# A change to a kernel

A Trainium2 kernel in raw Bass for eight cores. Each change is traced through the code before it is run; then its result is given, and at the end why.

## The inputs

From the reference program:

~~~python
kernel_name = 'mk_macaron_d1_jaxref_r8_6ba0c9'
~~~

The reference program's inputs, by name, type and shape, before any split over the cores:

~~~text
L0_attn_x: float32 [8, 512, 128]
L0_attn_w_qkv: float32 [384, 128]
L0_attn_w_out: float32 [128, 128]
L0_ffn_cn_w1: float32 [128, 128]
L0_ffn_cn_b1: float32 [128]
L0_ffn_cn_w2: float32 [128, 64]
L0_ffn_cn_b2: float32 [64]
L0_ffn_cn_w3: float32 [64, 32]
L0_ffn_cn_b3: float32 [32]
L0_ffn_cn_w4: float32 [32, 1]
L0_ffn_cn_b4: float32 [1]
L0_ffn_gc_w1: float32 [128, 64]
L0_ffn_gc_b1: float32 [64]
L0_ffn_gc_w2: float32 [64, 32]
L0_ffn_gc_b2: float32 [32]
L0_ffn_gc_w3: float32 [32, 1]
L0_ffn_gc_b3: float32 [1]
L0_ffn_adaptive_range: float32 [1]
~~~

## The kernel

This version passes the check below. Parts that the changes do not touch are left out, as marked.

~~~python
from contextlib import ExitStack
import concourse.bass as bass
from concourse import mybir
P = 128
F32 = mybir.dt.float32
BF16 = mybir.dt.bfloat16
ALU = mybir.AluOpType
ACT = mybir.ActivationFunctionType
AX_X = mybir.AxisListType.X
S, D, H = 512, 128, 16
DH = D // H
T = S // P
HALF_T = T // 2
HS = S // 2
PAIRS = H // 2
CYCLES = 3
EPS = 1e-5
BASE_COUPLING = 0.1
GF_SHARE, TF_SHARE = 0.7, 0.3
SCALE = float(DH) ** -0.5
Q_PARTS = [0, 0, 0, 1, 2, 1]
K_PARTS = [2, 1, 0, 0, 0, 1]
TERMS = len(Q_PARTS)
HC = 64
MAX_COL = TERMS * DH
QUARTER = 4
QUARTERS = H // QUARTER
VC = 32
GROUP = P // VC
GROUPS = H // GROUP
SLOTS = 8
SIDE = QUARTER * QUARTERS * T * HC
BLOCK = 2 * T * 2 * DH
WARM = (9, 2, 1), 9, (2, 3, 2, 11), 6
START_WARM = 3, 4
CYCLE_WARM = 6, 3, 2, 3, 7
RING = 3
LAST = PAIRS - 1
POOL_SPLITS = range(3, LAST)
DVE_TURNS = {4: 7}
PV_TAKEN = {34: 0, 55: 1, 67: 2}
# ... lines 42 to 48 left out
STEP_LIST = dve_steps()
STEPS = len(STEP_LIST)
def last_step(p):
    return STEP_LIST.index(("max", p, T - 1))
# ... lines 53 to 58 left out
        order.append(("exp", h, mt))
    return order, {item: n for n, item in enumerate(order)}
SMALL = [("ident", 128), ("w1", 128), ("w1t", 128), ("rowsign", 1), ("ar", 1), ("gb3", 1), ("b1", 1), ("b2", 1), ("b3", 1),
         ("gb1", 1), ("gb2", 1), ("w2", 64), ("g1", 64), ("w3", 64), ("g2", 32), ("w4", 2), ("g3", 128), ("b1row", 128),
         ("sign", 128), ("half_sign", 128)]
FIRST_SMALL = 128 * 3 + 8
LARGE = [("wqk0", 128), ("wqk1", 128), ("wv", 128), ("wo", D), ("cos", BLOCK), ("sin", BLOCK)]
# ... lines 66 to 71 left out
def macaron_kernel(nc, x, small, large, out):
    with ExitStack() as ctx:
        def sb(name, shape, dt=F32):
            return ctx.enter_context(nc.sbuf_tensor(name, shape, dt))
        ps = ctx.enter_context(nc.psum_tensor("ps", [P, 8, 512], F32))
        CHAIN, ZU, GLOBAL, WARM_BANK = (0, 1), (2, 5), 4, 7
        QK_BANKS, V_BANK = (5, 6), 7
        RING_BANKS, PV_BANK, SCORE_BANK = (0, 7, 1), 6, 2
        DEN_BANKS, ON_BANKS, Y_BANKS, LATE_PV_BANK = (4, 5), (2, 3), (0, 1), 3
        ring, ring_at = ring_order()
        TURN_K, TURN_Q = 0, 1
# ... lines 83 to 85 left out
        def w(name, rows=P):
            return smalls[0:rows, sw[name]]
        def lg(name):
            return larges[:, lw[name]]
        xs = [sb(f"x{i}", [P, T, D]) for i in range(4)]
        xn = sb("xn", [P, T, D])
        tx, tw1, tw2 = sb("tx", [P, T, D]), sb("tw1", [P, T, D]), sb("tw2", [P, T, D])
        out1, out2, acc = sb("out1", [P, T, D]), sb("out2", [P, T, D]), sb("acc", [P, T, D])
        stats, mv = sb("stats", [P, T, 6]), sb("mv", [P, T, 2])
        var, rstd, minus_half = sb("var", [P, T]), sb("rstd", [P, T]), sb("minus_half", [P, T])
        xT = sb("xT", [P, 2, HS])
        z = [None] + [sb(f"z{i}", [P, T, D]) for i in (1, 2)]
        us, zb = sb("us", [P, T, D]), sb("zb", [P, T, D])
        h1, h2, h3 = sb("h1", [P, 2, HS]), sb("h2", [P, 2, P]), sb("h3", [65, 2, P])
        cc = sb("cc", [P, 3, 2, 2])
        gm, gh1, gh2, gth = sb("gm", [P, 2]), sb("gh1", [64, 1]), sb("gh2", [32, 1]), sb("gth", [P, 1])
        s0 = sb("s0", [P, HALF_T])
        gb3h, ar_tf, ar_gf = sb("gb3h", [P, 1]), sb("ar_tf", [P, 1]), sb("ar_gf", [P, 1])
        w1both = smalls[:, sw["w1"].start:sw["w1t"].stop]
        ident_bf = sb("ident_bf", [P, P], BF16)
        table_probe = sb("table_probe", [P, 2])
        qk = sb("qk", [P, QUARTERS - 1, 2, BLOCK])
        rope_a, rope_b, rope = (sb(f"rope{i}", [P, QUARTERS, 2, BLOCK]) for i in range(3))
# ... lines 109 to 120 left out
        def s(name):
            if name not in sems:
                sems[name] = ctx.enter_context(nc.semaphore(name))
            return sems[name]
        for name in ("x_in0 x_in1 small_in rest_in large_in half_ready warm_ready w1t_ready weights_ready vst_ready tok_ready "
                     "ident_ready gh1_ready gh1_done gh2_ready gh2_done gth_ready gth_done s0_done "
                     "qk_ready0 qk_ready1 qk_kept1 qk_kept2 v_ready v_done s_ready s_used ring_ready ring_used k_turned q_turned k_filled q_filled "
                     "pair_filled "
                     "pv_ready pv_used den_ready rden_done on_done onT_ready onT_done proj_ready y2_done "
# ... lines 130 to 134 left out
        for name in ("copied_parts", "dve_m_hi", "dve_m_parts", "pool_m_hi", "pool_m_parts"):
            s(name)
        for a in range(2):
            for name in ("ln_stats ln_mv ln_var ln_rstd xn_done xT_ready xT_done gm_done L1_ready h1_done L2_ready h2_done L3_ready "
                         "h3_done L4_ready th_done zu_ready zb_done us_done c_done z_done u_done out1_done out2_done state_mul "
                         "tx_done tw1_done tw2_done acc_done y_done").split():
                s(f"{name}{a}")
        x_dram = x.rearrange("(p t) d -> p t d", t=T)
        out_dram = out.rearrange("(p t) d -> p t d", t=T)
        tiles = lambda a: slice(HALF_T * a, HALF_T * a + HALF_T)
# ... lines 145 to 190 left out
        def _(sp):
            sp.dma_start(xs[0][:, tiles(0)], x_dram[:, tiles(0)]).then_inc(s("x_in0"), 16)
            sp.dma_start(smalls[:, 0:FIRST_SMALL], small[:, 0:FIRST_SMALL]).then_inc(s("small_in"), 16)
            sp.wait_ge(s("small_in"), 16)
            sp.dma_start(larges[:], large).then_inc(s("large_in"), 16)
            for a in range(2):
                sp.wait_ge(s(f"y_done{a}"), 2 * HALF_T)
                sp.dma_start(out_dram[:, tiles(a)], xs[3][:, tiles(a)]).then_inc(s("out_done"), 16)
            sp.wait_ge(s("out_done"), 32)
        @block.gpsimd
        def _(pool):
# ... lines 202 to 207 left out
            def twist(dst, src, a, done, signs):
                for c in range(2):
                    to, of = slice(64 * c, 64 * c + 64), slice(64 - 64 * c, 128 - 64 * c)
                    sign = signs[:, to].unsqueeze(1).to_broadcast([P, HALF_T, 64])
                    last = nc.gpsimd.tensor_tensor(dst[:, tiles(a), to], src[:, tiles(a), of], sign, ALU.mult)
                last.then_inc(s(f"{done}{a}"), 1)
# ... lines 214 to 222 left out
            def attention_constants():
                nc.gpsimd.memset(vst[:].rearrange("p t h c -> p (t h c)"), 0.0).then_inc(s("vst_ready"), 1)
                pool.wait_ge(s("vst_ready"), 1)
                nc.gpsimd.memset(vst[:].rearrange("p t h c -> p (t h) c")[:, :, DH:DH + 1], 1.0)\
                    .then_inc(s("vst_ready"), 1)
            def feed_forward(n):
                for a in (1, 0):
                    pool.wait_ge(s(f"xn_done{a}"), HALF_T * (2 * n + 1))
                for a in range(2):
                    twist(tx, xn, a, "tx_done", w("sign"))
                for a in range(2):
                    state(n, 0, a, out1, tx, xn, "out1_done")
                    pool.wait_ge(s(f"out1_done{a}"), n + 1)
                    twist(tw1, out1, a, "tw1_done", w("sign"))
                for a in range(2):
                    state(n, 1, a, out2, tw1, out1, "out2_done")
                    pool.wait_ge(s(f"out2_done{a}"), n + 1)
                    twist(tw2, out2, a, "tw2_done", w("half_sign"))
            attention_constants()
            pool.wait_ge(s("half_ready"), 1)
            for a in range(2):
                invert(0, a)
            pool.wait_ge(s("rest_in"), 16)
            feed_forward(0)
            for a in range(2):
# ... lines 248 to 277 left out
        def _(dve):
            def token_stats(call, a, src):
                for t in range(HALF_T * a, HALF_T * a + HALF_T):
                    last = nc.vector.bn_stats(stats[:, t], src[:, t])
                last.then_inc(s(f"ln_stats{a}"), 1)
            def aggregate(call, a):
                dve.wait_ge(s(f"ln_stats{a}"), call + 1)
                for t in range(HALF_T * a, HALF_T * a + HALF_T):
                    last = nc.vector.bn_aggr(mv[:, t], stats[:, t])
                last.then_inc(s(f"ln_mv{a}"), 1)
            def variance(call, a):
                dve.wait_ge(s(f"ln_mv{a}"), call + 1)
                nc.vector.tensor_scalar(var[:, tiles(a)], mv[:, tiles(a), 1], EPS, None, ALU.add)\
                    .then_inc(s(f"ln_var{a}"), 1)
            def moments(call, a, src):
                token_stats(call, a, src)
                aggregate(call, a)
                variance(call, a)
            def normalise(call, a, src):
                dve.wait_ge(s(f"ln_rstd{a}"), call + 1)
                for t in range(HALF_T * a, HALF_T * a + HALF_T):
                    nc.vector.tensor_scalar(xn[:, t], src[:, t], mv[:, t, 0:1], rstd[:, t:t + 1],
                                            ALU.subtract, ALU.mult).then_inc(s(f"xn_done{a}"), 1)
            def first_layer(a):
                return ps[:, ZU[a]:ZU[a] + HALF_T, 0:2 * D].rearrange("p t (e d) -> p t e d", e=2)
            def sum_tokens(n, a):
                dve.wait_ge(s(f"xT_done{a}"), 2 * n + 1)
                nc.vector.tensor_reduce(gm[:, a:a + 1], xT[:, a], AX_X, ALU.add).then_inc(s(f"gm_done{a}"), 1)
            def take_z(n, a):
                for k in range(HALF_T):
                    dve.wait_ge(s(f"zu_ready{a}"), HALF_T * n + k + 1)
                    last = nc.vector.tensor_tensor(zb[:, HALF_T * a + k], first_layer(a)[:, k, 0], w("b1row"), ALU.add)
                last.then_inc(s(f"zb_done{a}"), 1)
            def keep_u(n, a):
                nc.vector.tensor_copy(us[:, tiles(a)], first_layer(a)[:, :, 1]).then_inc(s(f"us_done{a}"), 1)
            def coupling(n, c, a):
                it = CYCLES * n + c
                dve.wait_ge(s(f"th_done{a}"), it + 1)
                nc.vector.scalar_tensor_tensor(cc[:, c, a], ps[:, CHAIN[a], HS:HS + HALF_T], ar_tf[:], s0[:], ALU.mult, ALU.add)\
                    .then_inc(s(f"c_done{a}"), 1)
                dve.wait_ge(s(f"c_done{a}"), it + 1)
            def next_z(n, c, a):
                if c == 0:
                    dve.wait_ge(s(f"zb_done{a}"), n + 1)
                else:
                    dve.wait_ge(s(f"u_done{a}"), n + 1)
                for k in range(HALF_T):
                    t = HALF_T * a + k
                    nc.vector.scalar_tensor_tensor(z[c + 1][:, t], first_layer(a)[:, k, 1], cc[:, c, a, k:k + 1],
                                                   (zb, z[1])[c][:, t], ALU.mult, ALU.add).then_inc(s(f"z_done{a}"), 1)
            def next_u(n, a):
                dve.wait_ge(s(f"us_done{a}"), n + 1)
                for k in range(HALF_T):
                    last = nc.vector.scalar_tensor_tensor(first_layer(a)[:, k, 1], first_layer(a)[:, k, 0], cc[:, 0, a, k:k + 1],
                                                          us[:, HALF_T * a + k], ALU.mult, ALU.subtract, reverse1=True)
                last.then_inc(s(f"u_done{a}"), 1)
            def add_second(n, a):
                dve.wait_ge(s(f"out2_done{a}"), n + 1)
                half = lambda v: v[:, tiles(a)].rearrange("p t d -> p (t d)")
                nc.vector.scalar_tensor_tensor(half(acc), half(out2), 0.5, half(xs[2 * n]), ALU.mult, ALU.add)\
                    .then_inc(s(f"acc_done{a}"), 1)
            def finish(n, a):
                dve.wait_ge(s(f"tw2_done{a}"), n + 1)
                dve.wait_ge(s(f"acc_done{a}"), n + 1)
                for k in range(HALF_T):
                    t = HALF_T * a + k
                    nc.vector.scalar_tensor_tensor(xs[2 * n + 1][:, t], tw2[:, t], cc[:, 2, a, k:k + 1], acc[:, t],
                                                   ALU.mult, ALU.add).then_inc(s(f"y_done{a}"), 1)
            def feed_forward(n):
                for a in range(2):
                    sum_tokens(n, a)
                if n == 0:
                    nc.vector.tensor_copy(ident_bf[:], w("ident")).then_inc(s("ident_ready"), 1)
                    dve.wait_ge(s("rest_in"), 16)
                take_z(n, 0)
                dve.wait_ge(s("gth_done"), n + 1)
                nc.vector.tensor_scalar(s0[:], gth[:].to_broadcast([P, HALF_T]), ar_gf[:], BASE_COUPLING, ALU.mult, ALU.add)\
                    .then_inc(s("s0_done"), 1)
                dve.wait_ge(s("s0_done"), n + 1)
                coupling(n, 0, 0)
                next_z(n, 0, 0)
                take_z(n, 1)
                coupling(n, 0, 1)
                next_z(n, 0, 1)
                for a in range(2):
                    keep_u(n, a)
                    next_u(n, a)
                for a in range(2):
                    coupling(n, 1, a)
                    next_z(n, 1, a)
                for a in range(2):
                    add_second(n, a)
                coupling(n, 2, 0)
                finish(n, 0)
                if n == 0:
                    dve.wait_ge(s("y_done0"), HALF_T)
                    token_stats(1, 0, xs[1])
                coupling(n, 2, 1)
                if n == 0:
                    aggregate(1, 0)
                finish(n, 1)
                if n == 0:
                    variance(1, 0)
                    dve.wait_ge(s("y_done1"), HALF_T)
                    moments(1, 1, xs[1])
# ... lines 383 to 387 left out
            for a in range(2):
                dve.wait_ge(s(f"x_in{a}"), 16)
                moments(0, a, xs[0])
            for a in range(2):
                normalise(0, a, xs[0])
            dve.wait_ge(s("small_in"), 16)
            nc.vector.tensor_scalar(w("w1t"), w("w1t"), w("rowsign"), None, ALU.mult).then_inc(s("w1t_ready"), 1)
            nc.vector.tensor_scalar(ar_tf[:], w("ar"), TF_SHARE, None, ALU.mult)
            nc.vector.tensor_scalar(ar_gf[:], w("ar"), GF_SHARE, None, ALU.mult)
            nc.vector.tensor_scalar(gb3h[:], w("gb3"), 0.5, None, ALU.mult).then_inc(s("weights_ready"), 1)
            dve.wait_ge(s("weights_ready"), 2)
            feed_forward(0)
# ... lines 400 to 439 left out
            def residual(a):
                dve.wait_ge(s("proj_ready"), a + 1)
                half = lambda v: v[:, tiles(a)].rearrange("p t d -> p (t d)")
                nc.vector.tensor_tensor(half(xs[2]), ps[:, Y_BANKS[a], 0:HS], half(xs[1]), ALU.add)\
                    .then_inc(s("y2_done"), 1)
            for g in range(GROUPS):
                for a in range(2):
                    divide(g, a)
            residual(0)
            dve.wait_ge(s("y2_done"), 1)
            token_stats(2, 0, xs[2])
            aggregate(2, 0)
            variance(2, 0)
            residual(1)
            dve.wait_ge(s("y2_done"), 2)
            token_stats(2, 1, xs[2])
            aggregate(2, 1)
            variance(2, 1)
            for a in range(2):
                normalise(2, a, xs[2])
            feed_forward(1)
        @block.scalar
        def _(act):
            act.dma_start(xs[0][:, tiles(1)], x_dram[:, tiles(1)]).then_inc(s("x_in1"), 16)
            act.dma_start(smalls[:, FIRST_SMALL:], small[:, FIRST_SMALL:]).then_inc(s("rest_in"), 16)
            def copy(dst, src):
                return nc.scalar.activation(dst, src, ACT.Copy)
            def chain(a, rows, n):
                return ps[0:rows, CHAIN[a], 0:n]
            def take_xT(call, a):
                act.wait_ge(s(f"xT_ready{a}"), call + 1)
                copy(xT[:, a], chain(a, P, HS)).then_inc(s(f"xT_done{a}"), 1)
            def gelu1(it, a):
                act.wait_ge(s(f"L1_ready{a}"), HALF_T * (it + 1))
                bias = {"bias": w("b1")} if it % CYCLES == 0 else {}
                nc.scalar.activation(h1[:, a], chain(a, P, HS), ACT.Gelu, **bias).then_inc(s(f"h1_done{a}"), 1)
            def gelu2(it, a):
                act.wait_ge(s(f"L2_ready{a}"), it + 1)
                nc.scalar.activation(h2[:, a], chain(a, P, P), ACT.Gelu, bias=w("b2")).then_inc(s(f"h2_done{a}"), 1)
            def gelu3(it, a):
                act.wait_ge(s(f"L3_ready{a}"), it + 1)
                nc.scalar.activation(h3[0:64, a], chain(a, 64, P), ACT.Gelu, bias=w("b3", 64)).then_inc(s(f"h3_done{a}"), 1)
            def tanh(it, a):
                act.wait_ge(s(f"L4_ready{a}"), it + 1)
                nc.scalar.activation(ps[:, CHAIN[a], HS:HS + HALF_T], chain(a, P, HALF_T), ACT.Tanh, scale=0.5).then_inc(s(f"th_done{a}"), 1)
            def global1(n):
                act.wait_ge(s("gh1_ready"), n + 1)
                nc.scalar.activation(gh1[:], ps[0:64, GLOBAL, 0:1], ACT.Gelu, bias=w("gb1", 64), scale=1.0 / S)\
                    .then_inc(s("gh1_done"), 1)
            def global2(n):
                act.wait_ge(s("gh2_ready"), n + 1)
                nc.scalar.activation(gh2[:], ps[0:32, GLOBAL, 0:1], ACT.Gelu, bias=w("gb2", 32)).then_inc(s("gh2_done"), 1)
            def global3(n):
                act.wait_ge(s("gth_ready"), n + 1)
                nc.scalar.activation(gth[:], ps[:, GLOBAL, 0:1], ACT.Tanh, bias=gb3h[:], scale=0.5)\
                    .then_inc(s("gth_done"), 1)
            def feed_forward(n):
                first = CYCLES * n
                for a in range(2):
                    take_xT(2 * n, a)
                if n == 0:
                    act.wait_ge(s("weights_ready"), 2)
                    act.wait_ge(s("small_in"), 16)
                for a in range(2):
                    gelu1(first, a)
                global1(n)
                gelu2(first, 0)
                if n:
                    global2(n)
                gelu2(first, 1)
                if n == 0:
                    global2(n)
                gelu3(first, 0)
                global3(n)
                tanh(first, 0)
                gelu3(first, 1)
                tanh(first, 1)
                for it in range(first + 1, first + CYCLES):
                    gelu1(it, 0)
                    gelu2(it, 0)
                    gelu1(it, 1)
                    gelu3(it, 0)
                    gelu2(it, 1)
                    tanh(it, 0)
                    gelu3(it, 1)
                    tanh(it, 1)
            act.wait_ge(s("half_ready"), 1)
            nc.scalar.activation(table_probe[:, 0:1], minus_half[:, 0:1], ACT.Gelu)
            feed_forward(0)
            nc.scalar.activation(table_probe[:, 0:1], minus_half[:, 0:1], ACT.Exp)
            for a in range(2):
                take_xT(1, a)
            halves = lambda v: v.rearrange("p (e n) -> p e n", e=2)
            act.wait_ge(s("first_part0"), 1)
            for e in range(2):
                last = copy(one_side(0, e, 2 * e + 1, 1, 2),
# ... lines 536 to 579 left out
        def _(pe):
            def keep_warm(count, columns=S, bank=WARM_BANK):
                for _ in range(count):
                    nc.tensor.matmul(ps[:, bank, 0:columns], warm[:, 0:P], warm[:, 0:columns], start=True, stop=True)
            def transpose_x(call, a):
                for k in range(HALF_T):
                    pe.wait_ge(s(f"xn_done{a}"), HALF_T * call + k + 1)
                    last = nc.tensor.transpose(ps[:, CHAIN[a], P * k:P * k + P], xn[:, HALF_T * a + k], w("ident"))
                last.then_inc(s(f"xT_ready{a}"), 1)
            def layer1(n, a):
                pe.wait_ge(s(f"xT_done{a}"), 2 * n + 1)
                nc.tensor.matmul(ps[:, CHAIN[a], 0:HS], w("w1"), xT[:, a], start=True, stop=True)\
                    .then_inc(s(f"L1_ready{a}"), HALF_T)
            def turn_z(n, c, a, k):
                pe.wait_ge(s(f"z_done{a}"), 2 * HALF_T * n + HALF_T * (c - 1) + k + 1)
                nc.tensor.transpose(ps[:, CHAIN[a], P * k:P * k + P], z[c][:, HALF_T * a + k], w("ident"))\
                    .then_inc(s(f"L1_ready{a}"), 1)
            def both(n, a, k):
                if k == 0:
                    pe.wait_ge(s("w1t_ready"), 1)
                nc.tensor.matmul(ps[:, ZU[a] + k, 0:2 * D], xT[:, a, P * k:P * k + P], w1both,
                                 start=True, stop=True)\
                    .then_inc(s(f"zu_ready{a}"), 1)
            def layer2(it, a):
                pe.wait_ge(s(f"h1_done{a}"), it + 1)
                for k in range(HALF_T):
                    last = nc.tensor.matmul(ps[64 * k:64 * k + 64, CHAIN[a], 0:P], w("w2"), h1[:, a, P * k:P * k + P],
                                            start=True, stop=True)
                last.then_inc(s(f"L2_ready{a}"), 1)
            def layer3(it, a):
                pe.wait_ge(s(f"h2_done{a}"), it + 1)
                nc.tensor.matmul(ps[0:64, CHAIN[a], 0:P], w("w3"), h2[:, a], start=True, stop=True)\
                    .then_inc(s(f"L3_ready{a}"), 1)
            def layer4(it, a):
                pe.wait_ge(s(f"h3_done{a}"), it + 1)
                nc.tensor.matmul(ps[:, CHAIN[a], 0:HALF_T], h3[:, a], w("w4", 65), start=True, stop=True)\
                    .then_inc(s(f"L4_ready{a}"), 1)
            def global1(n):
                for a in range(2):
                    pe.wait_ge(s(f"gm_done{a}"), n + 1)
                    last = nc.tensor.matmul(ps[0:64, GLOBAL, 0:1], w("g1"), gm[:, a:a + 1], start=(a == 0), stop=(a == 1))
                last.then_inc(s("gh1_ready"), 1)
            def global2(n):
                pe.wait_ge(s("gh1_done"), n + 1)
                nc.tensor.matmul(ps[0:32, GLOBAL, 0:1], w("g2", 64), gh1[:], start=True, stop=True)\
                    .then_inc(s("gh2_ready"), 1)
            def global3(n):
                pe.wait_ge(s("gh2_done"), n + 1)
                nc.tensor.matmul(ps[:, GLOBAL, 0:1], w("g3", 32), gh2[:], start=True, stop=True)\
                    .then_inc(s("gth_ready"), 1)
            def feed_forward(n):
                first = CYCLES * n
                transpose_x(2 * n, 0)
                if n:
                    keep_warm(START_WARM[0], P)
                transpose_x(2 * n, 1)
                if n:
                    keep_warm(START_WARM[1], P)
                for a in range(2):
                    layer1(n, a)
                if n == 0:
                    pe.wait_ge(s("rest_in"), 16)
                global1(n)
                layer2(first, 0)
                both(n, 0, 0)
                layer2(first, 1)
                global2(n)
                layer3(first, 0)
                both(n, 0, 1)
                global3(n)
                layer3(first, 1)
                layer4(first, 0)
                both(n, 1, 0)
                both(n, 1, 1)
                layer4(first, 1)
                fill = CYCLE_WARM
                for c in range(1, CYCLES):
                    it = first + c
                    for k in range(HALF_T):
                        turn_z(n, c, 0, k)
                    keep_warm(fill[0], P)
                    layer2(it, 0)
                    for k in range(HALF_T):
                        turn_z(n, c, 1, k)
                    keep_warm(fill[1], P)
                    layer3(it, 0)
                    layer2(it, 1)
                    keep_warm(fill[2], P)
                    layer4(it, 0)
                    keep_warm(fill[3], P)
                    layer3(it, 1)
                    keep_warm(fill[4], P)
                    layer4(it, 1)
            pe.wait_ge(s("warm_ready"), 1)
            keep_warm(WARM[0][0])
            for a in range(2):
                pe.wait_ge(s(f"ln_var{a}"), 1)
                keep_warm(WARM[0][1 + a])
            pe.wait_ge(s("small_in"), 16)
            feed_forward(0)
            keep_warm(WARM[1])
            transpose_x(1, 0)
            keep_warm(1)
            transpose_x(1, 1)
            keep_warm(1)
            pe.wait_ge(s("large_in"), 16)
            both_halves = xT[:].rearrange("p a s -> p (a s)")
# ... lines 687 to 770 left out
                    last = nc.tensor.transpose(ps[:, DEN_BANKS[a], P * k:P * k + P], oT[:, g, P * t:P * t + P], w("ident"))
# ... lines 772 to 775 left out
                    last = nc.tensor.transpose(ps[:, ON_BANKS[a], P * k:P * k + P], on[:, HALF_T * a + k], w("ident"))
                last.then_inc(s("onT_ready"), 1)
            def project(a):
                pe.wait_ge(s("onT_done"), a + 1)
                for k in range(HALF_T):
                    t = HALF_T * a + k
                    last = nc.tensor.matmul(ps[:, Y_BANKS[a], D * k:D * k + D], onT[:, P * t:P * t + P], lg("wo"),
                                            start=True, stop=True)
                last.then_inc(s("proj_ready"), 1)
# ... lines 785 to 819 left out
            keep_warm(WARM[2][2])
            for a in range(2):
                project(a)
            keep_warm(WARM[2][3])
            feed_forward(1)
def shape_constants(np):
    half = DH // 2
# ... lines 827 to 829 left out
        one = np.stack([v.astype(np.float32).reshape(P, T, half) for v in two], axis=2)
        return np.broadcast_to(one[:, None, :, None], (P, 2, T, 2, 2, half)).reshape(P, BLOCK)
    cos, sin = by_token([np.cos(ang)] * 2), by_token([-np.sin(ang), np.sin(ang)])
    sign = np.repeat(np.array([1, -1, -1, 1], np.float32), 32)
    return {"cos": cos, "sin": sin, "ident": np.eye(P, dtype=np.float32), "sign": np.tile(sign, (P, 1)), "half_sign": np.tile(sign / 2, (P, 1)),
            "rowsign": np.repeat(np.array([-1, 1, 1, -1], np.float32), 32)[:, None]}
def kernel(L0_attn_x, L0_attn_w_qkv, L0_attn_w_out, L0_ffn_cn_w1, L0_ffn_cn_b1, L0_ffn_cn_w2, L0_ffn_cn_b2,
# ... lines 837 to 844 left out
    const = shape_constants(np)
    w_qkv = asarray(L0_attn_w_qkv)
    w1 = asarray(L0_ffn_cn_w1)
    def tall(v, width=1):
        return np.repeat(asarray(v).reshape(1, -1), P, axis=0)[:, :width]
    def fields(layout, found):
        where, width = columns(layout)
        pack = np.zeros((P, width), np.float32)
        for name, v in found.items():
            pack[0:v.shape[0], where[name]] = v
        return pack
    w3 = np.zeros((P, 64), np.float32)
    w4 = np.zeros((65, 2), np.float32)
    w4[64] = asarray(L0_ffn_cn_b4)
# ... lines 859 to 861 left out
    col = lambda v, n=1: np.tile(asarray(v).reshape(-1, 1), (n, 1))
    small = fields(SMALL, {
        "ident": const["ident"], "w1": w1, "w1t": w1[np.r_[64:128, 0:64]], "w2": asarray(L0_ffn_cn_w2), "w3": w3, "w4": w4,
        "g1": asarray(L0_ffn_gc_w1), "g2": asarray(L0_ffn_gc_w2), "g3": np.repeat(asarray(L0_ffn_gc_w3), P, axis=1),
        "sign": const["sign"], "half_sign": const["half_sign"], "b1": col(L0_ffn_cn_b1), "b1row": tall(L0_ffn_cn_b1, D), "b2": col(L0_ffn_cn_b2, 2), "b3": col(L0_ffn_cn_b3, 2),
        "gb1": col(L0_ffn_gc_b1), "gb2": col(L0_ffn_gc_b2), "gb3": tall(L0_ffn_gc_b3),
        "ar": tall(L0_ffn_adaptive_range), "rowsign": const["rowsign"]})
    wq, wk, wv = w_qkv[0:D], w_qkv[D:2 * D], w_qkv[2 * D:3 * D]
# ... lines 870 to 874 left out
    dram = lambda name, shape, kind: nc.dram_tensor(name, shape, F32, kind=kind).ap()
# ... lines 876 to 881 left out
~~~

## The check

Each version is built for the chip and then run in the instruction-level simulator with its race detector on. The run must end, and the outputs must be finite and agree with the reference within bounds. A version can fail by a data race, a semaphore race, a deadlock, NaN or inf, wrong values, a read of memory that it has not written, or a refusal by the build. The simulator fills memory that was never written with NaN and refuses most reads of bytes that still belong to an earlier tile. The race detector takes semaphore waits and drains, with what follows from them, as order. Queue order serves between TensorE's matmuls and transposes, except in the row-tile case below; on another engine it does not order a compute instruction's write after an earlier compute instruction's read, whatever the distance. It also counts as data races, when nothing orders them, two engines on one PSUM bank and 32-partition quadrant, reads included; two matmuls from different row tiles of one tiling mode into one bank and quadrant; and two Pool instructions in which different Q7 cores both read or both write the same 16 partitions, the cores being counted from each operand's start partition. A wait on an engine's compute instruction covers its earlier compute instructions. Most reads of SBUF or PSUM bytes last written under another tensor's name are refused, padding included.

## Change 1, to the kernel above

~~~diff
--- before.py
+++ after.py
@@ -31,8 +31,8 @@
 SLOTS = 8
 SIDE = QUARTER * QUARTERS * T * HC
 BLOCK = 2 * T * 2 * DH
-WARM = (9, 2, 1), 9, (2, 3, 2, 11), 6
-START_WARM = 3, 4
+WARM = 8, 7, (2, 3, 2), 6
+START_WARM = 2, 1, 3
 CYCLE_WARM = 6, 3, 2, 3, 7
 RING = 3
 LAST = PAIRS - 1
@@ -59,7 +59,7 @@
         order.append(("exp", h, mt))
     return order, {item: n for n, item in enumerate(order)}
 SMALL = [("ident", 128), ("w1", 128), ("w1t", 128), ("rowsign", 1), ("ar", 1), ("gb3", 1), ("b1", 1), ("b2", 1), ("b3", 1),
-         ("gb1", 1), ("gb2", 1), ("w2", 64), ("g1", 64), ("w3", 64), ("g2", 32), ("w4", 2), ("g3", 128), ("b1row", 128),
+         ("gb1", 1), ("gb2", 1), ("g1", 64), ("w2", 64), ("w3", 64), ("g2", 32), ("w4", 2), ("g3", 128),
          ("sign", 128), ("half_sign", 128)]
 FIRST_SMALL = 128 * 3 + 8
 LARGE = [("wqk0", 128), ("wqk1", 128), ("wv", 128), ("wo", D), ("cos", BLOCK), ("sin", BLOCK)]
@@ -75,6 +75,7 @@
             return ctx.enter_context(nc.sbuf_tensor(name, shape, dt))
         ps = ctx.enter_context(nc.psum_tensor("ps", [P, 8, 512], F32))
         CHAIN, ZU, GLOBAL, WARM_BANK = (0, 1), (2, 5), 4, 7
+        MEAN_COL, CENTERED_COL = 8, P
         QK_BANKS, V_BANK = (5, 6), 7
         RING_BANKS, PV_BANK, SCORE_BANK = (0, 7, 1), 6, 2
         DEN_BANKS, ON_BANKS, Y_BANKS, LATE_PV_BANK = (4, 5), (2, 3), (0, 1), 3
@@ -94,14 +95,16 @@
         stats, mv = sb("stats", [P, T, 6]), sb("mv", [P, T, 2])
         var, rstd, minus_half = sb("var", [P, T]), sb("rstd", [P, T]), sb("minus_half", [P, T])
         xT = sb("xT", [P, 2, HS])
-        z = [None] + [sb(f"z{i}", [P, T, D]) for i in (1, 2)]
-        us, zb = sb("us", [P, T, D]), sb("zb", [P, T, D])
+        xc = sb("xc", [P, T, D])
+        z = [sb(f"z{i}", [P, T, D]) for i in range(3)]
+        u = [sb(f"u{i}", [P, T, D]) for i in range(2)]
         h1, h2, h3 = sb("h1", [P, 2, HS]), sb("h2", [P, 2, P]), sb("h3", [65, 2, P])
         cc = sb("cc", [P, 3, 2, 2])
-        gm, gh1, gh2, gth = sb("gm", [P, 2]), sb("gh1", [64, 1]), sb("gh2", [32, 1]), sb("gth", [P, 1])
+        gm, gh1, gh2, gth = sb("gm", [P, 1]), sb("gh1", [64, 1]), sb("gh2", [32, 1]), sb("gth", [P, 1])
         s0 = sb("s0", [P, HALF_T])
         gb3h, ar_tf, ar_gf = sb("gb3h", [P, 1]), sb("ar_tf", [P, 1]), sb("ar_gf", [P, 1])
         w1both = smalls[:, sw["w1"].start:sw["w1t"].stop]
+        center, centered = sb("center", [P, P]), sb("centered", [P, 2 * D + 64])
         ident_bf = sb("ident_bf", [P, P], BF16)
         table_probe = sb("table_probe", [P, 2])
         qk = sb("qk", [P, QUARTERS - 1, 2, BLOCK])
@@ -123,7 +126,7 @@
                 sems[name] = ctx.enter_context(nc.semaphore(name))
             return sems[name]
         for name in ("x_in0 x_in1 small_in rest_in large_in half_ready warm_ready w1t_ready weights_ready vst_ready tok_ready "
-                     "ident_ready gh1_ready gh1_done gh2_ready gh2_done gth_ready gth_done s0_done "
+                     "ident_ready center_ready cw_ready cw_done gm_ready gm_done gh1_ready gh1_done gh2_ready gh2_done gth_ready gth_done s0_done "
                      "qk_ready0 qk_ready1 qk_kept1 qk_kept2 v_ready v_done s_ready s_used ring_ready ring_used k_turned q_turned k_filled q_filled "
                      "pair_filled "
                      "pv_ready pv_used den_ready rden_done on_done onT_ready onT_done proj_ready y2_done "
@@ -135,8 +138,8 @@
         for name in ("copied_parts", "dve_m_hi", "dve_m_parts", "pool_m_hi", "pool_m_parts"):
             s(name)
         for a in range(2):
-            for name in ("ln_stats ln_mv ln_var ln_rstd xn_done xT_ready xT_done gm_done L1_ready h1_done L2_ready h2_done L3_ready "
-                         "h3_done L4_ready th_done zu_ready zb_done us_done c_done z_done u_done out1_done out2_done state_mul "
+            for name in ("ln_stats ln_mv ln_var ln_rstd xc_done xn_done xT_ready xT_done L1_ready h1_done L2_ready h2_done L3_ready "
+                         "h3_done L4_ready th_done z_ready u_ready us_done c_done z_done u_done out1_done out2_done state_mul "
                          "tx_done tw1_done tw2_done acc_done y_done").split():
                 s(f"{name}{a}")
         x_dram = x.rearrange("(p t) d -> p t d", t=T)
@@ -236,6 +239,7 @@
                     twist(tw1, out1, a, "tw1_done", w("sign"))
                 for a in range(2):
                     state(n, 1, a, out2, tw1, out1, "out2_done")
+                for a in range(2):
                     pool.wait_ge(s(f"out2_done{a}"), n + 1)
                     twist(tw2, out2, a, "tw2_done", w("half_sign"))
             attention_constants()
@@ -300,16 +304,23 @@
                                             ALU.subtract, ALU.mult).then_inc(s(f"xn_done{a}"), 1)
             def first_layer(a):
                 return ps[:, ZU[a]:ZU[a] + HALF_T, 0:2 * D].rearrange("p t (e d) -> p t e d", e=2)
-            def sum_tokens(n, a):
-                dve.wait_ge(s(f"xT_done{a}"), 2 * n + 1)
-                nc.vector.tensor_reduce(gm[:, a:a + 1], xT[:, a], AX_X, ALU.add).then_inc(s(f"gm_done{a}"), 1)
+            def scaled(n, dst, src, t):
+                if n == 0:
+                    return nc.vector.tensor_scalar(dst[:, t], src, rstd[:, t:t + 1], -1.0, ALU.mult, ALU.mult)
+                return nc.vector.tensor_scalar(dst[:, t], src, rstd[:, t:t + 1], None, ALU.mult)
             def take_z(n, a):
-                for k in range(HALF_T):
-                    dve.wait_ge(s(f"zu_ready{a}"), HALF_T * n + k + 1)
-                    last = nc.vector.tensor_tensor(zb[:, HALF_T * a + k], first_layer(a)[:, k, 0], w("b1row"), ALU.add)
-                last.then_inc(s(f"zb_done{a}"), 1)
-            def keep_u(n, a):
-                nc.vector.tensor_copy(us[:, tiles(a)], first_layer(a)[:, :, 1]).then_inc(s(f"us_done{a}"), 1)
+                dve.wait_ge(s(f"ln_rstd{a}"), 2 * n + 1)
+                for k in range(HALF_T):
+                    dve.wait_ge(s(f"z_ready{a}"), HALF_T * n + k + 1)
+                    scaled(n, z[0], first_layer(a)[:, k, 0], HALF_T * a + k).then_inc(s(f"z_done{a}"), 1)
+            def take_u(n, a):
+                for k in range(HALF_T):
+                    dve.wait_ge(s(f"u_ready{a}"), HALF_T * n + k + 1)
+                    last = scaled(n, u[0], first_layer(a)[:, k, 1], HALF_T * a + k)
+                last.then_inc(s(f"us_done{a}"), 1)
+            def take_mean(n):
+                dve.wait_ge(s("gm_ready"), n + 1)
+                nc.vector.tensor_copy(gm[:], ps[:, GLOBAL, MEAN_COL:MEAN_COL + 1]).then_inc(s("gm_done"), 1)
             def coupling(n, c, a):
                 it = CYCLES * n + c
                 dve.wait_ge(s(f"th_done{a}"), it + 1)
@@ -317,19 +328,17 @@
                     .then_inc(s(f"c_done{a}"), 1)
                 dve.wait_ge(s(f"c_done{a}"), it + 1)
             def next_z(n, c, a):
-                if c == 0:
-                    dve.wait_ge(s(f"zb_done{a}"), n + 1)
-                else:
-                    dve.wait_ge(s(f"u_done{a}"), n + 1)
+                dve.wait_ge(s(f"{('us_done', 'u_done')[c]}{a}"), n + 1)
+                dve.wait_ge(s(f"z_done{a}"), HALF_T * (CYCLES * n + c + 1))
                 for k in range(HALF_T):
                     t = HALF_T * a + k
-                    nc.vector.scalar_tensor_tensor(z[c + 1][:, t], first_layer(a)[:, k, 1], cc[:, c, a, k:k + 1],
-                                                   (zb, z[1])[c][:, t], ALU.mult, ALU.add).then_inc(s(f"z_done{a}"), 1)
+                    nc.vector.scalar_tensor_tensor(z[c + 1][:, t], u[c][:, t], cc[:, c, a, k:k + 1], z[c][:, t],
+                                                   ALU.mult, ALU.add).then_inc(s(f"z_done{a}"), 1)
             def next_u(n, a):
-                dve.wait_ge(s(f"us_done{a}"), n + 1)
-                for k in range(HALF_T):
-                    last = nc.vector.scalar_tensor_tensor(first_layer(a)[:, k, 1], first_layer(a)[:, k, 0], cc[:, 0, a, k:k + 1],
-                                                          us[:, HALF_T * a + k], ALU.mult, ALU.subtract, reverse1=True)
+                for k in range(HALF_T):
+                    t = HALF_T * a + k
+                    last = nc.vector.scalar_tensor_tensor(u[1][:, t], z[0][:, t], cc[:, 0, a, k:k + 1], u[0][:, t],
+                                                          ALU.mult, ALU.subtract, reverse1=True)
                 last.then_inc(s(f"u_done{a}"), 1)
             def add_second(n, a):
                 dve.wait_ge(s(f"out2_done{a}"), n + 1)
@@ -344,23 +353,28 @@
                     nc.vector.scalar_tensor_tensor(xs[2 * n + 1][:, t], tw2[:, t], cc[:, 2, a, k:k + 1], acc[:, t],
                                                    ALU.mult, ALU.add).then_inc(s(f"y_done{a}"), 1)
             def feed_forward(n):
-                for a in range(2):
-                    sum_tokens(n, a)
+                if n == 0:
+                    normalise(0, 0, xs[0])
+                take_z(n, 0)
+                take_z(n, 1)
+                take_mean(n)
+                if n:
+                    normalise(2, 0, xs[2])
+                normalise(2 * n, 1, xs[2 * n])
+                take_u(n, 0)
                 if n == 0:
                     nc.vector.tensor_copy(ident_bf[:], w("ident")).then_inc(s("ident_ready"), 1)
-                    dve.wait_ge(s("rest_in"), 16)
-                take_z(n, 0)
+                    nc.vector.tensor_scalar(center[:], w("ident"), -1.0 / D, None, ALU.add).then_inc(s("center_ready"), 1)
                 dve.wait_ge(s("gth_done"), n + 1)
                 nc.vector.tensor_scalar(s0[:], gth[:].to_broadcast([P, HALF_T]), ar_gf[:], BASE_COUPLING, ALU.mult, ALU.add)\
                     .then_inc(s("s0_done"), 1)
                 dve.wait_ge(s("s0_done"), n + 1)
                 coupling(n, 0, 0)
                 next_z(n, 0, 0)
-                take_z(n, 1)
+                take_u(n, 1)
                 coupling(n, 0, 1)
                 next_z(n, 0, 1)
                 for a in range(2):
-                    keep_u(n, a)
                     next_u(n, a)
                 for a in range(2):
                     coupling(n, 1, a)
@@ -388,8 +402,6 @@
             for a in range(2):
                 dve.wait_ge(s(f"x_in{a}"), 16)
                 moments(0, a, xs[0])
-            for a in range(2):
-                normalise(0, a, xs[0])
             dve.wait_ge(s("small_in"), 16)
             nc.vector.tensor_scalar(w("w1t"), w("w1t"), w("rowsign"), None, ALU.mult).then_inc(s("w1t_ready"), 1)
             nc.vector.tensor_scalar(ar_tf[:], w("ar"), TF_SHARE, None, ALU.mult)
@@ -445,18 +457,11 @@
             for g in range(GROUPS):
                 for a in range(2):
                     divide(g, a)
-            residual(0)
-            dve.wait_ge(s("y2_done"), 1)
-            token_stats(2, 0, xs[2])
-            aggregate(2, 0)
-            variance(2, 0)
-            residual(1)
-            dve.wait_ge(s("y2_done"), 2)
-            token_stats(2, 1, xs[2])
-            aggregate(2, 1)
-            variance(2, 1)
-            for a in range(2):
-                normalise(2, a, xs[2])
+            for a in range(2):
+                residual(a)
+            for a in range(2):
+                dve.wait_ge(s("y2_done"), a + 1)
+                moments(2, a, xs[2])
             feed_forward(1)
         @block.scalar
         def _(act):
@@ -469,10 +474,13 @@
             def take_xT(call, a):
                 act.wait_ge(s(f"xT_ready{a}"), call + 1)
                 copy(xT[:, a], chain(a, P, HS)).then_inc(s(f"xT_done{a}"), 1)
+            def subtract_mean(a, k):
+                t = HALF_T * a + k
+                act.wait_ge(s(f"ln_mv{a}"), 1)
+                nc.scalar.activation(xc[:, t], xs[0][:, t], ACT.Identity, bias=mv[:, t, 0:1], scale=-1.0).then_inc(s(f"xc_done{a}"), 1)
             def gelu1(it, a):
                 act.wait_ge(s(f"L1_ready{a}"), HALF_T * (it + 1))
-                bias = {"bias": w("b1")} if it % CYCLES == 0 else {}
-                nc.scalar.activation(h1[:, a], chain(a, P, HS), ACT.Gelu, **bias).then_inc(s(f"h1_done{a}"), 1)
+                nc.scalar.activation(h1[:, a], chain(a, P, HS), ACT.Gelu, bias=w("b1")).then_inc(s(f"h1_done{a}"), 1)
             def gelu2(it, a):
                 act.wait_ge(s(f"L2_ready{a}"), it + 1)
                 nc.scalar.activation(h2[:, a], chain(a, P, P), ACT.Gelu, bias=w("b2")).then_inc(s(f"h2_done{a}"), 1)
@@ -484,7 +492,7 @@
                 nc.scalar.activation(ps[:, CHAIN[a], HS:HS + HALF_T], chain(a, P, HALF_T), ACT.Tanh, scale=0.5).then_inc(s(f"th_done{a}"), 1)
             def global1(n):
                 act.wait_ge(s("gh1_ready"), n + 1)
-                nc.scalar.activation(gh1[:], ps[0:64, GLOBAL, 0:1], ACT.Gelu, bias=w("gb1", 64), scale=1.0 / S)\
+                nc.scalar.activation(gh1[:], ps[0:64, GLOBAL, 0:1], ACT.Gelu, bias=w("gb1", 64), scale=(-1.0, 1.0)[n] / S)\
                     .then_inc(s("gh1_done"), 1)
             def global2(n):
                 act.wait_ge(s("gh2_ready"), n + 1)
@@ -495,22 +503,37 @@
                     .then_inc(s("gth_done"), 1)
             def feed_forward(n):
                 first = CYCLES * n
-                for a in range(2):
-                    take_xT(2 * n, a)
                 if n == 0:
+                    subtract_mean(0, 0)
+                    subtract_mean(0, 1)
+                    subtract_mean(1, 0)
+                    take_xT(0, 0)
+                    subtract_mean(1, 1)
+                    take_xT(0, 1)
                     act.wait_ge(s("weights_ready"), 2)
                     act.wait_ge(s("small_in"), 16)
-                for a in range(2):
-                    gelu1(first, a)
-                global1(n)
+                    act.wait_ge(s("rest_in"), 16)
+                else:
+                    for a in range(2):
+                        take_xT(2, a)
+                gelu1(first, 0)
+                if n == 0:
+                    global1(n)
                 gelu2(first, 0)
                 if n:
+                    global1(n)
+                    gelu1(first, 1)
                     global2(n)
-                gelu2(first, 1)
-                if n == 0:
+                else:
                     global2(n)
+                    gelu1(first, 1)
                 gelu3(first, 0)
-                global3(n)
+                if n:
+                    gelu2(first, 1)
+                    global3(n)
+                else:
+                    global3(n)
+                    gelu2(first, 1)
                 tanh(first, 0)
                 gelu3(first, 1)
                 tanh(first, 1)
@@ -527,6 +550,8 @@
             nc.scalar.activation(table_probe[:, 0:1], minus_half[:, 0:1], ACT.Gelu)
             feed_forward(0)
             nc.scalar.activation(table_probe[:, 0:1], minus_half[:, 0:1], ACT.Exp)
+            act.wait_ge(s("cw_ready"), 1)
+            copy(centered[:], ps[:, GLOBAL, CENTERED_COL:CENTERED_COL + 2 * D + 64]).then_inc(s("cw_done"), 1)
             for a in range(2):
                 take_xT(1, a)
             halves = lambda v: v.rearrange("p (e n) -> p e n", e=2)
@@ -581,25 +606,52 @@
             def keep_warm(count, columns=S, bank=WARM_BANK):
                 for _ in range(count):
                     nc.tensor.matmul(ps[:, bank, 0:columns], warm[:, 0:P], warm[:, 0:columns], start=True, stop=True)
-            def transpose_x(call, a):
-                for k in range(HALF_T):
-                    pe.wait_ge(s(f"xn_done{a}"), HALF_T * call + k + 1)
-                    last = nc.tensor.transpose(ps[:, CHAIN[a], P * k:P * k + P], xn[:, HALF_T * a + k], w("ident"))
-                last.then_inc(s(f"xT_ready{a}"), 1)
-            def layer1(n, a):
-                pe.wait_ge(s(f"xT_done{a}"), 2 * n + 1)
-                nc.tensor.matmul(ps[:, CHAIN[a], 0:HS], w("w1"), xT[:, a], start=True, stop=True)\
-                    .then_inc(s(f"L1_ready{a}"), HALF_T)
+            def transpose_x(call, a, k):
+                t = HALF_T * a + k
+                if call == 0:
+                    pe.wait_ge(s(f"xc_done{a}"), k + 1)
+                elif call == 1:
+                    pe.wait_ge(s(f"xn_done{a}"), HALF_T + k + 1)
+                else:
+                    pe.wait_ge(s("y2_done"), a + 1)
+                one = nc.tensor.transpose(ps[:, CHAIN[a], P * k:P * k + P], (xc, xn, xs[2])[call][:, t], w("ident"))
+                if k == HALF_T - 1:
+                    one.then_inc(s(f"xT_ready{a}"), 1)
+            def transpose_half(call, a):
+                for k in range(HALF_T):
+                    transpose_x(call, a, k)
             def turn_z(n, c, a, k):
-                pe.wait_ge(s(f"z_done{a}"), 2 * HALF_T * n + HALF_T * (c - 1) + k + 1)
+                pe.wait_ge(s(f"z_done{a}"), HALF_T * (CYCLES * n + c) + k + 1)
                 nc.tensor.transpose(ps[:, CHAIN[a], P * k:P * k + P], z[c][:, HALF_T * a + k], w("ident"))\
                     .then_inc(s(f"L1_ready{a}"), 1)
-            def both(n, a, k):
-                if k == 0:
+            def first_weights(n, name):
+                if n == 0:
+                    return w(name)
+                return centered[:, {"w1": slice(0, D), "w1t": slice(D, 2 * D), "g1": slice(2 * D, 2 * D + 64)}[name]]
+            def first_product(n, name, column, a, k):
+                return nc.tensor.matmul(ps[:, ZU[a] + k, column:column + D], xT[:, a, P * k:P * k + P], first_weights(n, name),
+                                        start=True, stop=True)
+            def product_z(n, a):
+                pe.wait_ge(s(f"xT_done{a}"), 2 * n + 1)
+                if n:
+                    pe.wait_ge(s("cw_done"), 1)
+                for k in range(HALF_T):
+                    first_product(n, "w1", 0, a, k).then_inc(s(f"z_ready{a}"), 1)
+            def product_u(n, a, k):
+                if n == 0 and a == 0 and k == 0:
                     pe.wait_ge(s("w1t_ready"), 1)
-                nc.tensor.matmul(ps[:, ZU[a] + k, 0:2 * D], xT[:, a, P * k:P * k + P], w1both,
-                                 start=True, stop=True)\
-                    .then_inc(s(f"zu_ready{a}"), 1)
+                first_product(n, "w1t", D, a, k).then_inc(s(f"u_ready{a}"), 1)
+            def mean(n):
+                for t in range(T):
+                    pe.wait_ge(s(f"ln_rstd{t // HALF_T}"), 2 * n + 1)
+                    last = nc.tensor.matmul(ps[:, GLOBAL, MEAN_COL:MEAN_COL + 1], (xc, xs[2])[n][:, t], rstd[:, t:t + 1],
+                                            start=(t == 0), stop=(t == T - 1))
+                last.then_inc(s("gm_ready"), 1)
+            def center_weights():
+                pe.wait_ge(s("center_ready"), 1)
+                nc.tensor.matmul(ps[:, GLOBAL, CENTERED_COL:CENTERED_COL + 2 * D], center[:], w1both, start=True, stop=True)
+                nc.tensor.matmul(ps[:, GLOBAL, CENTERED_COL + 2 * D:CENTERED_COL + 2 * D + 64], center[:], w("g1"),
+                                 start=True, stop=True).then_inc(s("cw_ready"), 1)
             def layer2(it, a):
                 pe.wait_ge(s(f"h1_done{a}"), it + 1)
                 for k in range(HALF_T):
@@ -615,10 +667,9 @@
                 nc.tensor.matmul(ps[:, CHAIN[a], 0:HALF_T], h3[:, a], w("w4", 65), start=True, stop=True)\
                     .then_inc(s(f"L4_ready{a}"), 1)
             def global1(n):
-                for a in range(2):
-                    pe.wait_ge(s(f"gm_done{a}"), n + 1)
-                    last = nc.tensor.matmul(ps[0:64, GLOBAL, 0:1], w("g1"), gm[:, a:a + 1], start=(a == 0), stop=(a == 1))
-                last.then_inc(s("gh1_ready"), 1)
+                pe.wait_ge(s("gm_done"), n + 1)
+                nc.tensor.matmul(ps[0:64, GLOBAL, 0:1], first_weights(n, "g1"), gm[:], start=True, stop=True)\
+                    .then_inc(s("gh1_ready"), 1)
             def global2(n):
                 pe.wait_ge(s("gh1_done"), n + 1)
                 nc.tensor.matmul(ps[0:32, GLOBAL, 0:1], w("g2", 64), gh1[:], start=True, stop=True)\
@@ -627,31 +678,62 @@
                 pe.wait_ge(s("gh2_done"), n + 1)
                 nc.tensor.matmul(ps[:, GLOBAL, 0:1], w("g3", 32), gh2[:], start=True, stop=True)\
                     .then_inc(s("gth_ready"), 1)
+            def turn_half(n, c, a):
+                for k in range(HALF_T):
+                    turn_z(n, c, a, k)
+            def first_cycle():
+                transpose_half(0, 0)
+                transpose_x(0, 1, 0)
+                product_z(0, 0)
+                transpose_x(0, 1, 1)
+                mean(0)
+                turn_half(0, 0, 0)
+                product_z(0, 1)
+                pe.wait_ge(s("rest_in"), 16)
+                global1(0)
+                layer2(0, 0)
+                turn_half(0, 0, 1)
+                global2(0)
+                product_u(0, 0, 0)
+                layer3(0, 0)
+                global3(0)
+                layer2(0, 1)
+                layer4(0, 0)
+                product_u(0, 0, 1)
+                layer3(0, 1)
+                product_u(0, 1, 0)
+                product_u(0, 1, 1)
+                layer4(0, 1)
+            def fourth_cycle():
+                keep_warm(START_WARM[0], P)
+                transpose_half(2, 0)
+                keep_warm(START_WARM[1], P)
+                transpose_half(2, 1)
+                keep_warm(START_WARM[2], P)
+                product_z(1, 0)
+                product_z(1, 1)
+                product_u(1, 0, 0)
+                product_u(1, 0, 1)
+                turn_half(1, 0, 0)
+                mean(1)
+                turn_half(1, 0, 1)
+                layer2(CYCLES, 0)
+                global1(1)
+                product_u(1, 1, 0)
+                layer3(CYCLES, 0)
+                global2(1)
+                layer2(CYCLES, 1)
+                global3(1)
+                layer4(CYCLES, 0)
+                layer3(CYCLES, 1)
+                product_u(1, 1, 1)
+                layer4(CYCLES, 1)
             def feed_forward(n):
                 first = CYCLES * n
-                transpose_x(2 * n, 0)
-                if n:
-                    keep_warm(START_WARM[0], P)
-                transpose_x(2 * n, 1)
-                if n:
-                    keep_warm(START_WARM[1], P)
-                for a in range(2):
-                    layer1(n, a)
                 if n == 0:
-                    pe.wait_ge(s("rest_in"), 16)
-                global1(n)
-                layer2(first, 0)
-                both(n, 0, 0)
-                layer2(first, 1)
-                global2(n)
-                layer3(first, 0)
-                both(n, 0, 1)
-                global3(n)
-                layer3(first, 1)
-                layer4(first, 0)
-                both(n, 1, 0)
-                both(n, 1, 1)
-                layer4(first, 1)
+                    first_cycle()
+                else:
+                    fourth_cycle()
                 fill = CYCLE_WARM
                 for c in range(1, CYCLES):
                     it = first + c
@@ -671,16 +753,14 @@
                     keep_warm(fill[4], P)
                     layer4(it, 1)
             pe.wait_ge(s("warm_ready"), 1)
-            keep_warm(WARM[0][0])
-            for a in range(2):
-                pe.wait_ge(s(f"ln_var{a}"), 1)
-                keep_warm(WARM[0][1 + a])
+            keep_warm(WARM[0])
             pe.wait_ge(s("small_in"), 16)
             feed_forward(0)
+            center_weights()
             keep_warm(WARM[1])
-            transpose_x(1, 0)
+            transpose_half(1, 0)
             keep_warm(1)
-            transpose_x(1, 1)
+            transpose_half(1, 1)
             keep_warm(1)
             pe.wait_ge(s("large_in"), 16)
             both_halves = xT[:].rearrange("p a s -> p (a s)")
@@ -820,7 +900,6 @@
             keep_warm(WARM[2][2])
             for a in range(2):
                 project(a)
-            keep_warm(WARM[2][3])
             feed_forward(1)
 def shape_constants(np):
     half = DH // 2
@@ -863,7 +942,7 @@
     small = fields(SMALL, {
         "ident": const["ident"], "w1": w1, "w1t": w1[np.r_[64:128, 0:64]], "w2": asarray(L0_ffn_cn_w2), "w3": w3, "w4": w4,
         "g1": asarray(L0_ffn_gc_w1), "g2": asarray(L0_ffn_gc_w2), "g3": np.repeat(asarray(L0_ffn_gc_w3), P, axis=1),
-        "sign": const["sign"], "half_sign": const["half_sign"], "b1": col(L0_ffn_cn_b1), "b1row": tall(L0_ffn_cn_b1, D), "b2": col(L0_ffn_cn_b2, 2), "b3": col(L0_ffn_cn_b3, 2),
+        "sign": const["sign"], "half_sign": const["half_sign"], "b1": col(L0_ffn_cn_b1), "b2": col(L0_ffn_cn_b2, 2), "b3": col(L0_ffn_cn_b3, 2),
         "gb1": col(L0_ffn_gc_b1), "gb2": col(L0_ffn_gc_b2), "gb3": tall(L0_ffn_gc_b3),
         "ar": tall(L0_ffn_adaptive_range), "rowsign": const["rowsign"]})
     wq, wk, wv = w_qkv[0:D], w_qkv[D:2 * D], w_qkv[2 * D:3 * D]
~~~

### Trace

1. Hunks in order.
 - Constants: WARM and START_WARM reshaped. SMALL swaps w2 and g1 and drops b1row.
 - New names: columns 8 and 128 of GLOBAL (bank 4); SBUF `xc`, `z0`, `u0`, `u1`, `center`, `centered`; `gm` becomes [P,1].
 - Semaphores: adds center_ready, cw_ready/done, gm_ready, xc_done, z_ready and u_ready; drops zu_ready and zb_done.
 - Pool: the second `twist(tw2 …)` loop is split.
 - DVE: `scaled`, `take_z`, `take_u` and `take_mean` read PSUM banks 2, 3, 5, 6 and 4. `next_z` and `next_u` move to SBUF. Normalises are reordered, and the residual and stats loops rearranged.
 - ACT: `subtract_mean`, bias b1 always, scale ±1/S, a new order, and the copy of `centered`.
 - PE: `product_z`, `product_u`, `mean`, `center_weights`, `first_cycle`, `fourth_cycle`.
 - Host: b1row removed.

2. Layout. FIRST_SMALL is 128*3+8 = 392: ident, w1, w1t, then rowsign, ar, gb3, b1, b2, b3, gb1, gb2. That is still eight singles. g1 is the first field after it, brought by rest_in. PE waits `rest_in` before `global1(0)`, and no remaining printed line uses b1row. The layout closes.

3. Algebra. `xc = Identity(-x + mean)`, so call 0 transposes −(x−mean). `scaled` for n=0 multiplies by rstd and −1.0, which gives the normalised product. `gh1` uses −1/S for n=0. For n=1, raw xs[2] is used with centred weights: `center` is I − 1/D, symmetric, so center.T @ w1 removes the mean. Rows of w1t include the sign because DVE wrote it in place and PE waits w1t_ready first. b1 is now added in every `gelu1`, and z no longer holds it, so this is consistent.

4. Could the first cycle deadlock? PE: transposes on xc_done, `product_z(0,0)` on xT_done0, `mean(0)` on ln_rstd, then `turn_half(0,0,0)` on z_done0 ≥ 1, 2. DVE: `normalise(0,0)`, then `take_z(0,0)` raises z_done0 to 2. PE goes on to `product_z(0,1)`; DVE `take_z(0,1)` gives z_done1 = 2, then `take_mean` sees gm_ready 1 and gives gm_done 1, which releases `global1(0)`. ACT runs gelu1(0), global1, gelu2(0), global2, gelu1(1), gelu3(0), global3, gelu2(1). PE issues global1, layer2(0), turn 1, global2, layer3(0), global3, layer2(1), layer4(0). No cycle appears.

5. Counts of z_done. Each run adds 2 (take_z) + 2 + 2 = 6 per half. `next_z(0,0)` waits 2, `next_z(0,1)` waits 4, `turn_z(0,2)` waits 5 and 6. For n=1: take_z reaches 8, `next_z` waits 2*4 = 8, and `turn_z(1,0)` waits 7 and 8. The counts agree.

6. GLOBAL bank 4. `center_weights` writes columns 128 to 447 after cycle 3. The last ACT read there is global3, which precedes ACT's gelu3 of later cycles; PE waited their h3_done. DVE's read at column 8 precedes gm_done, which PE also waited. Columns end at 128+320 = 448, inside the bank. This bank is ordered.

7. Banks of ZU in the first cycle: half 0 is banks 2 and 3, half 1 banks 5 and 6. `product_u(0,0,0)` writes bank 2, columns 128 to 255, while `take_z` reads columns 0 to 127 of that bank. Is the read finished? `turn_half(0,0,0)` and `turn_half(0,0,1)` come earlier on PE and wait z_done0 ≥ 2 and z_done1 ≥ 2, so all take_z reads are over. Half 0's `take_u` reads k=0 in bank 2 while PE writes k=1 in bank 3, a different bank. Ordered.

8. Same question in `fourth_cycle`. PE order: `product_z(1,0)`, `product_z(1,1)`, `product_u(1,0,0)`, `product_u(1,0,1)`, and only then `turn_half(1,0,0)`.
 - `product_z(1,0)` writes bank 2 (z_ready0 = 3) and bank 3 (z_ready0 = 4). `product_z(1,1)` waits only xT_done1 ≥ 3 and cw_done.
 - `product_u` has one wait, under `if n == 0 and a == 0 and k == 0`, so none for n=1. It writes bank 2, all 128 partitions.
 - DVE `take_z(1,0)` waits ln_rstd0 ≥ 3 and `z_ready0` ≥ 3, then reads bank 2. Its z_done0 = 7 is first awaited in `turn_half(1,0,0)`, after both u products.
 - Reverse direction: the increment DVE awaits sits on `product_z`, issued before `product_u`, so it does not cover that matmul. u_ready0 is awaited only in `take_u`, later on DVE.
 
 No edge orders the PE write of bank 2 against the DVE read of bank 2. The Trainium skill's PSUM page says two engines on one bank and quadrant collide even at disjoint columns, and that guarding goes by bank. Bank 3 has the same fault at k=1.

9. Could ln_rstd supply the missing order? ln_rstd0 ≥ 3 follows the variance of xs[2], whose chain comes from y2_done, before `transpose_half(2,0)` on PE. It may make take_z late in time, but the printed chain carries no increment after `product_u`. The body of `invert` is left out; nothing printed lets it follow product_u. PE reaches those matmuls with no DVE wait beyond y2_done.

10. Remaining places. `product_u(1,1,0)` follows `turn_half(1,0,1)`, so it is ordered. `transpose_x(2,a)` writes bank a after y2_done a+1, which covers the residual's read. `subtract_mean` reads mv after ln_mv; DVE's rewrite of mv comes after results that depend on it.

11. Weighing: values, counts and queue order hold on the printed lines. The one fault is the n=1 product_u writing banks 2 and 3 against take_z, with no semaphore path either way. A detector that works from wait order should report it as a PSUM bank race, whatever the timing. The forecast is a data race.

Verdict before the run: it fails with a data race (chance of passing: 7 in 100).

### Result

The version failed with a data race.

~~~text
PsumBankConflict: PSUM bank conflict (core 0): DVE READ(ps) and the earlier PE WRITE(ps) both use PSUM bank 2, partitions 0-31, and nothing orders them: the earlier instruction is PE instruction #501 and engine DVE is only synchronized with PE instructions through #497.
Prior Instruction I-1677 :  PE Matmult out=[dt.float32@ps_set+1152:[[4096, 128], [1, 128]]] in=[dt.float32@centered_set+128:[[320, 128], [1, 128]], dt.float32@xT_set:[[512, 128], [1, 128]]] start_tensor_calc=True stop_tensor_calc=True tile_size=(128, 128) tile_position=(0, 0)  update:S[u_ready0]++1
Current Instruction I-507 : DVE TensorScalarPtr wait:S[z_ready0]>=3 out=[dt.float32@z0_set:[[512, 128], [1, 128]]] in=[dt.float32@ps_set+1024:[[4096, 128], [1, 128]], dt.float32@rstd_set:[[4, 128], [1, 1]]] op0=AluOpType.mult reverse0=False op1=AluOpType.bypass reverse1=False apply_transpose=False is_tensor_scalar_addr=False is_scalar_tensor_tensor=False is_tensor_tensor_scan=False negate_second_output=False  update:S[z_done0]++1
  Fil
~~~

## Trying a fix

Step 8 of the trace found this fault. PE #501 is `product_u(1, 0, 0)`, writing bank 2; I-507 is `take_z(1, 0)` at k=0, whose `z_ready0` >= 3 reaches only #497. The waits of `turn_half(1, 0, 0)` must come before both u products; moving it covers bank 3 too.

~~~diff
--- before.py
+++ after.py
@@ -713,7 +713,7 @@
                 product_z(1, 0)
                 product_z(1, 1)
+                turn_half(1, 0, 0)
                 product_u(1, 0, 0)
                 product_u(1, 0, 1)
-                turn_half(1, 0, 0)
                 mean(1)
                 turn_half(1, 0, 1)
~~~

`turn_half(1, 0, 0)` waits for `z_done0` at 7 and 8, so both half-0 reads end before a u product writes banks 2 and 3. DVE reaches those counts with only `product_z` and `ln_rstd0`, and waits for `u_ready0` later, so no deadlock arises. No count changes. Half 1 already follows `turn_half(1, 0, 1)`. The remaining risk is a second fault further on, or one in lines left out; it looks small. Chance of passing: 87 in 100.

The patched version passed the check.

The run confirms the order: behind `turn_half(1, 0, 0)`, both u products follow the half-0 reads of `take_z`, so the patch cures the race; it was not run on a chip. It gives up the overlap of those products with these reads. `product_u(1, 0, 0)` now also waits for the k=1 read, slightly more than bank 2 needs. The move for bank 3 was not tested alone. No other printed place needs mending.

## Why change 1 failed

The deciding rule is that PSUM is ordered by bank and quadrant, disjoint columns included, as the PSUM page of the Trainium skill states. Before the change, `both` wrote columns `0:2 * D` in one matmul, and DVE's reads waited for its `zu_ready`, so no second write came behind the awaited one. On a chip an actual overlap raises `PSUM_COLLISION`, and the colliding read mostly gets wrong data; whether the two overlap in time there was not run.

The trace in hindsight. The forecast was right, by the real cause. Step 8 decided it: same writer, same reader, same bank, same awaited semaphore. Step 9 rested partly on the left-out `invert`; the message, which gives how far DVE is synchronized with PE, settles that doubt. The same fault at bank 3 that step 8 names is not in the message; the patched version moves that product behind `turn_half(1, 0, 0)` too.

To carry over. When a matmul is split so that its second part writes other columns of a bank and quadrant that another engine reads after the first part, check in every cycle's order that either the second part waits for that read or the read waits for the second part.
